# A change to a kernel

A Trainium2 kernel in raw Bass. Each change is traced through the code before it is run; then its result is given, and at the end why.

## The inputs

From the reference program:

~~~python
kernel_name = 'mk_decoder_postln_d1_seqx_r4_cb35d7'
~~~

The reference program's inputs, by name, type and shape:

~~~text
x: float32 [4, 1024, 256]
ctx_1024: float32 [4, 64, 256]
L0_attn_W_in: float32 [512, 256]
L0_attn_conv_w: float32 [256, 1, 5]
L0_attn_conv_b: float32 [256]
L0_attn_a_param: float32 [256]
L0_attn_W_out: float32 [256, 256]
L0_attn_ln_w: float32 [256]
L0_attn_ln_b: float32 [256]
L0_xattn_Wq: float32 [256, 256]
L0_xattn_Wk: float32 [256, 256]
L0_xattn_Wv: float32 [256, 256]
L0_xattn_gru_wih: float32 [768, 256]
L0_xattn_gru_whh: float32 [768, 256]
L0_xattn_gru_bih: float32 [768]
L0_xattn_gru_bhh: float32 [768]
L0_xattn_slot_norm_w: float32 [256]
L0_xattn_input_norm_w: float32 [256]
L0_ffn_gate_w: float32 [8, 256]
L0_ffn_expert_w: float32 [8, 256, 256]
~~~

## The kernel

This version passes the check below. Parts that the changes do not touch are left out, as marked.

~~~python
from contextlib import ExitStack
import concourse.bass as bass
from concourse import mybir
ALU = mybir.AluOpType
ACT = mybir.ActivationFunctionType
F32 = mybir.dt.float32
F32R = mybir.dt.float32r
I32 = mybir.dt.int32
AX_X = mybir.AxisListType.X
P = 128
BANK = 512
EPS_LN = 1e-5
EPS_RMS = 1e-6
EPS_ATTN = 1e-6
B = 4
ITERS = 3
RSQRT_SEED = 0x5F3759DF
PASSES = ((0, 0), (1, 0), (0, 1))
def decoder_layer(nc, x, xT, ctxT, vecs, w_inT, w_outT, wq, wkT, wvT, wihT, whhT, gateT, expertT,
                  lnw, lnb, ident_in, order_in, out, x1_dram):
    TOK, D = x.shape
    M = ctxT.shape[1] // B
    T = TOK // B
    C = D // P
    J = T // BANK
    TJ = BANK // P
    NT = T // P
    G3 = wihT.shape[1]
    E = gateT.shape[1]
# ... lines 30 to 38 left out
    x1_f = x1_dram.rearrange("(p r) d -> p (r d)", p=P).rearrange("p (c b t) -> p c b t", c=C, b=B)
    out_v = out.rearrange("(b t p) d -> p b t d", b=B, p=P)
    xT_v = xT.rearrange("(c p) (b t) -> p c b t", p=P, b=B)
    def chunks(w):
        return w.rearrange("(c p) n -> p c n", p=P)
    root = ExitStack()
    with root:
        def space(stack, side=None):
            def sb(name, shape, dt=F32):
                return stack.enter_context(nc.sbuf_tensor(name, shape, dt, side=side))
            return sb
        def sem(name):
            return root.enter_context(nc.semaphore(name))
        sb = space(root)
        psum = root.enter_context(nc.psum_tensor("psum", [P, 8, BANK], F32))
        slots = [sb("slots_hi", [P, C, B, T], F32R), sb("slots_lo", [P, C, B, T], F32R)]
        full = sb("slots_full", [P, C, B, T])
        gru = sb("gru", [P, 2 * B, BANK])
        vec = sb("vec", [P, C, NV])
        ident = sb("ident", [P, P])
        mean_h = [sb(f"mean_half{h}", [P, P], F32R) for h in range(2)]
        ones_h = sb("ones_halves", [P, P], F32R)
        mean_f = sb("mean_f", [P, P])
# ... lines 62 to 64 left out
        s_hi, s_lo, sq_done, ssum_done = sem("s_hi"), sem("s_lo"), sem("sq_done"), sem("ssum_done")
# ... lines 66 to 131 left out
        fold = [sb2(f"fold{i}", [P, C, B, 2 * M], F32R) for i in range(2)]
# ... lines 133 to 137 left out
        HG = G3 // 2
# ... lines 139 to 148 left out
        GB, VB, OB, TB = 0, 2, 4, 6
# ... lines 150 to 157 left out
        with nc.Block() as block:
# ... lines 159 to 365 left out
            def _(pe):
# ... lines 367 to 400 left out
                def context_square():
# ... lines 402 to 404 left out
                    for c in range(C):
                        last = pe.matmul(psum[:, 0, 0:B * M], mean_f[:], kT[:, c, :], start=c == 0, stop=c == C - 1)
                    last.then_inc(ctx_ms, 1)
                def keys_and_values():
                    pe.wait_ge(ctx_n, C)
                    for banks, w, done in (((1, 2), wk_r, k_mm), ((3, 0), wv_r, v_mm)):
                        for c in range(C):
                            for k in range(C):
                                last = pe.matmul(psum[:, banks[c], 0:B * M], w[:, k, c * P:(c + 1) * P], cx[:, k, :],
                                                 start=k == 0, stop=k == C - 1)
                            last.then_inc(done, 1)
                def folded():
                    pe.wait_ge(k_ev, C)
                    for c in range(C):
                        for k in range(C):
                            last = pe.matmul(psum[:, 1 + c, 0:B * M], wq_r[:, k, c * P:(c + 1) * P], kT[:, k, :],
                                             start=k == 0, stop=k == C - 1)
                        last.then_inc(fold_mm, 1)
                def value_inputs():
# ... lines 424 to 426 left out
                    for b in range(B):
                        for h in range(2):
# ... lines 429 to 432 left out
                            for k in range(C):
                                last = pe.matmul(psum[:, i % 4, 0:HG], vd[:, k, b].rearrange("p h m -> p (h m)"),
# ... lines 435 to 453 left out
            def _(dve):
# ... lines 455 to 512 left out
                def low_parts():
# ... lines 514 to 521 left out
                    for b in range(B):
                        for h in range(2):
                            i = 2 * b + h
                            part = slice(h * HG, (h + 1) * HG)
# ... lines 526 to 528 left out
                def second(b):
                    for j in range(J):
                        if b == B - 1 and j == 1:
                            context_norm()
                        part = res[:, b % 2, tiles(j), :]
# ... lines 534 to 574 left out
        p1.close()
        score_mm, topped, exped, inverted = sem("score_mm"), sem("topped"), sem("exped"), sem("inverted")
        stack_hi, stack_lo, d_mm, d_ln, d_rd = sem("stack_hi"), sem("stack_lo"), sem("d_mm"), sem("d_ln"), sem("d_rd")
        attn_done, at_hi, at_lo = sem("attn_done"), sem("at_hi"), sem("at_lo")
        r_mm, hn_mm, xn_mm, z_mm = sem("r_mm"), sem("hn_mm"), sem("xn_mm"), sem("z_mm")
        r_act, z_act, n_act, t_dve, t2_dve = sem("r_act"), sem("z_act"), sem("n_act"), sem("t_dve"), sem("t2_dve")
# ... lines 581 to 596 stand in the diff
        NB = 2 * J
        def X(u):
            return gru[:, u % 3, :]
        def Z(u):
            return gru[:, 3 + u % 3, :]
        def DF(u):
# ... lines 603 to 608 stand in the diff
            return q // U, (q // C) % J, q % C
        def square_sum(f, m):
            return gru[:, NB * f + m, :] if f < 2 else ssb[:, (NB * f + m) % 2, :]
# ... lines 612 to 617 stand in the diff
                    n = NB * f + m
                    h, j = m // J, m % J
                    pe.wait_ge(ss_lo, n + 1)
                    if m == 0 and f > 0:
                        pe.wait_ge(d_ln, f)
                    for d in range(2):
                        last = pe.matmul(psum[:, S_B + j, :], mean_h[h][:], ssp[d][:, n % 2, :],
                                         start=h == 0 and d == 0, stop=h == 1 and d == 1)
                    last.then_inc(ss_mm, 1)
                def scores(f):
                    pe.wait_ge(s_hi, NB * f + NB)
                    pe.wait_ge(s_lo, NB * f + NB)
                    pe.wait_ge(ss_ln, f + 1)
                    for j in range(J):
                        todo = [(h, c, w, d) for h in range(2) for c in range(C) for w, d in PASSES]
                        for i, (h, c, w, d) in enumerate(todo):
                            b = seq(f, h)
                            last = pe.matmul(psum[:, S_B + j, :], fold[w][:, c, b, :], slots[d][:, c, b, blk(j)],
                                             start=i == 0, stop=i == len(todo) - 1)
                        last.then_inc(score_mm, 1)
                def sums(f):
                    pe.wait_ge(stack_lo, f + 1)
                    for j in range(J):
                        for d in range(2):
                            last = pe.matmul(psum[:, S_B + j, :], ones_h[:], stack[d][:, blk(j)],
                                             start=d == 0, stop=d == 1)
                    last.then_inc(d_mm, 1)
                def unit(k, q, between=None):
# ... lines 646 to 654 left out
                    def run(bank, pairs, start=True, stop=True):
                        for i, (w, d) in enumerate(pairs):
                            last = pe.matmul(psum[:, bank, :], w, d, start=start and i == 0,
# ... lines 658 to 677 left out
                    run(Z_B + u % 2, hidden(1) + update(1)).then_inc(z_mm, 1)
# ... lines 679 to 682 left out
                for m in range(NB):
                    mean_squares(0, m)
                scores(0)
                sums(0)
                mean_squares(1, 0)
                mean_squares(1, 1)
# ... lines 689 to 706 stand in the diff
                    n = NB * f + m
                    act.wait_ge(ssum_done, n + 1)
                    if n > 1:
                        act.wait_ge(ss_mm, n - 1)
                    act.activation(ssp[0][:, n % 2, :], square_sum(f, m), ACT.Copy).then_inc(ss_hi, 1)
                def rms(f):
                    act.wait_ge(ss_mm, NB * f + NB)
                    if f > 0:
                        act.wait_ge(attn_done, f)
                    act.preload_act_table_set("natural_log_exp_and_others")
                    act.activation(pair_banks(inv), psum[:, S_B:S_B + J, :], ACT.Ln,
                                   bias=epsc[:, 0:1]).then_inc(ss_ln, 1)
                    act.wait_ge(ss_ln, f + 1)
                    act.activation(inv[:], inv[:], ACT.Exp, scale=-0.5).then_inc(rstd_done, 1)
                def exponentials(f):
                    act.wait_ge(topped, 2 * f + 2)
                    act.activation(sc[:], sc[:], ACT.Exp, bias=small[:, 1:2],
                                   accum_out=small[:, 2:3]).then_inc(exped, 1)
                def normaliser(f):
                    act.wait_ge(d_mm, f + 1)
                    act.preload_act_table_set("natural_log_exp_and_others")
                    act.activation(pair_banks(inv), psum[:, S_B:S_B + J, :], ACT.Ln,
                                   bias=epsc[:, 1:2]).then_inc(d_ln, 1)
                    act.wait_ge(d_ln, f + 1)
                    act.activation(inv[:], inv[:], ACT.Exp, scale=-1.0).then_inc(d_rd, 1)
                def r_gate(k, q):
                    c, u = q % C, QU * k + q
                    act.wait_ge(r_mm, u + 1)
                    if u > 2:
                        act.wait_ge(s_dve, u - 2)
                    act.activation(X(u), psum[:, R_B + u % 2, :], ACT.Sigmoid,
                                   bias=brz[:, c, 0:1]).then_inc(r_act, 1)
                def n_gate(k, q):
                    c, u = q % C, QU * k + q
                    act.wait_ge(t2_dve, u + 1)
                    act.activation(X(u), X(u), ACT.Tanh, bias=col(c, V_BIH + 2)).then_inc(n_act, 1)
                def z_gate(k, q):
                    c, u = q % C, QU * k + q
                    act.wait_ge(z_mm, u + 1)
                    if u > 2:
                        act.wait_ge(s_dve, u - 2)
                    act.activation(Z(u), psum[:, Z_B + u % 2, :], ACT.Sigmoid,
                                   bias=brz[:, c, 1:2]).then_inc(z_act, 1)
                def squares(k, m):
                    h, j = m // J, m % J
                    act.wait_ge(s_dve, QU * k + C * (m + 1))
                    act.wait_ge(ssum_done, NB * (k + 2) + m)
                    act.activation(sqb[:], full[:, :, seq(k, h), blk(j)], ACT.Square).then_inc(sq_done, 1)
# ... lines 755 to 757 left out
                rms(0)
                ss_high(1, 0)
                ss_high(1, 1)
                exponentials(0)
                normaliser(0)
# ... lines 763 to 770 stand in the diff
                    if prev:
                        squares(k - 1, 3)
                    r_gate(k, 1)
                    if prev:
                        ss_high(k + 1, 3)
# ... lines 776 to 783 stand in the diff
                        squares(k, 0)
                    r_gate(k, 3)
                    if later:
                        ss_high(k + 2, 0)
# ... lines 788 to 795 stand in the diff
                        squares(k, 1)
                    r_gate(k, 5)
                    if later:
                        ss_high(k + 2, 1)
# ... lines 800 to 807 stand in the diff
                        squares(k, 2)
                    r_gate(k, 7)
                    if later:
# ... lines 811 to 816 stand in the diff
                    h, j, c = place(q)
                    u = QU * k + q
                    pool.wait_ge(n_act, u + 1)
                    if u > 1:
                        pool.wait_ge(e_dve, u - 1)
                    pool.tensor_tensor(DF(u), full[:, c, seq(k, h), blk(j)], X(u), ALU.subtract).then_inc(d_pool, 1)
                def add_squares(k, m):
# ... lines 824 to 826 left out
                    pool.wait_ge(ss_lo, n - 1)
                    pool.tensor_tensor(square_sum(f, m), sqb[:, 0, :], sqb[:, 1, :], ALU.add).then_inc(ssum_done, 1)
                def low(k, m, c):
                    h, j = m // J, m % J
                    b = seq(k, h)
                    pool.wait_ge(s_hi, NB * (k + 2) + m + 1)
                    last = pool.tensor_tensor(slots[1][:, c, b, blk(j)], full[:, c, b, blk(j)],
# ... lines 834 to 841 stand in the diff
                        low(k - 1, 3, 0)
                    difference(k, 1)
                    if prev:
                        low(k - 1, 3, 1)
                    for m in range(3):
                        difference(k, 2 * m + 2)
                        if later:
                            add_squares(k, m)
                            low(k, m, 0)
# ... lines 851 to 856 stand in the diff
                    n = NB * f + m
                    dve.wait_ge(ss_hi, n + 1)
                    dve.tensor_tensor(ssp[1][:, n % 2, :], square_sum(f, m), ssp[0][:, n % 2, :].bitcast(F32),
                                      ALU.subtract).then_inc(ss_lo, 1)
                def tops(f):
                    dve.wait_ge(rstd_done, f + 1)
                    dve.wait_ge(score_mm, J * f + J)
                    dve.tensor_tensor_reduce(pair_banks(sc), psum[:, S_B:S_B + J, :], pair_banks(inv), scale=1.0,
                                             scalar=-3.0e38, op0=ALU.mult, op1=ALU.max,
                                             accum_out=small[:, 0:1]).then_inc(topped, 1)
                    dve.wait_ge(topped, 2 * f + 1)
                    dve.tensor_scalar(small[:, 1:2], small[:, 0:1], -1.0, None, ALU.mult).then_inc(topped, 1)
                def weights(f):
                    dve.wait_ge(exped, f + 1)
                    dve.reciprocal(small[:, 3:4], small[:, 2:3]).then_inc(inverted, 1)
                    dve.wait_ge(inverted, f + 1)
                    dve.tensor_scalar(stack[0][:], sc[:], small[:, 3:4], None, ALU.mult).then_inc(stack_hi, 1)
                    dve.wait_ge(stack_hi, f + 1)
                    dve.scalar_tensor_tensor(out=stack[1][:], in0=sc[:], scalar=small[:, 3:4],
                                             in1=stack[0][:].bitcast(F32), op0=ALU.mult,
                                             op1=ALU.subtract).then_inc(stack_lo, 1)
                def attention(f):
# ... lines 879 to 892 left out
                def candidate(k, q):
                    c, u = q % C, QU * k + q
                    dve.wait_ge(r_act, u + 1)
                    dve.wait_ge(hn_mm, u + 1)
                    dve.scalar_tensor_tensor(out=X(u), in0=psum[:, HN_B, :], scalar=col(c, V_BHH + 2), in1=X(u),
                                             op0=ALU.add, op1=ALU.mult).then_inc(t_dve, 1)
                    dve.wait_ge(t_dve, u + 1)
                    dve.wait_ge(xn_mm, u + 1)
                    dve.tensor_tensor(X(u), psum[:, XN_B, :], X(u), ALU.add).then_inc(t2_dve, 1)
# ... lines 902 to 909 left out
                def high(k, m):
                    h, j = m // J, m % J
                    dve.wait_ge(s_dve, QU * k + C * (m + 1))
                    dve.tensor_copy(slots[0][:, :, seq(k, h), blk(j)],
                                    full[:, :, seq(k, h), blk(j)]).then_inc(s_hi, 1)
# ... lines 915 to 918 left out
                tops(0)
                weights(0)
                attention(0)
                ss_low(1, 2)
                ss_low(1, 3)
                def settle(k, q):
# ... lines 925 to 932 stand in the diff
                    candidate(k, 1)
                    settle(k, 0)
                    if prev:
# ... lines 936 to 950 stand in the diff
                    if later:
# ... lines 952 to 988 stand in the diff
        rt = sb5("route_tmp", [P, TJ, E])
        mx = sb5("mx", [P, 2, TJ])
        epsv = sb5("eps_var", [P, 2, TJ])
        yg = sb5("y_group", [P, 2, TJ, D])
        og = sb5("out_group", [P, 2, TJ, D])
        st3 = sb5("st3", [P, TJ, 6])
# ... lines 995 to 1028 stand in the diff
                    sp.dma_start(out_v[:, b, j * TJ:(j + 1) * TJ], og[:, i % 2]).then_inc(out_saved[i % 2], 16)
                for r in range(2):
# ... lines 1031 to 1061 stand in the diff
            @block.scalar
            def _(act):
# ... lines 1064 to 1081 stand in the diff
                    act.wait_ge(ln_done, i + 1)
                    act.activation(rs3[:, i % 2, :], rs3[:, i % 2, :], ACT.Exp, scale=-0.5).then_inc(rs_done, 1)
                def normalise(i):
                    act.wait_ge(nm_done, i + 1)
                    if i > 1:
                        act.wait_ge(out_saved[i % 2], 16 * (i // 2))
                    for t in range(TJ):
# ... lines 1089 to 1101 stand in the diff
                    if i + 1 < NB3:
                        copy_stats(i + 1)
                    if i > 0:
                        normalise(i - 1)
                    if i + 2 < NB3:
                        prepare(i + 2)
                    inverse(i)
# ... lines 1109 to 1130 stand in the diff
                    if i > 1:
                        pe.wait_ge(routed, i - 1)
                    for t in range(TJ):
                        last = pe.transpose(psum[:, SC_B + i % 2, t * NS:(t + 1) * NS],
# ... lines 1135 to 1142 stand in the diff
                            pe.wait_ge(ew_lo, p + 1)
                        else:
# ... lines 1145 to 1164 stand in the diff
                    if i + 1 < NB3:
                        scores(i + 1)
                    expert(i, 1)
                    if i + 1 < NB3:
                        stat_transpose(i + 1)
                    expert(i, 2)
# ... lines 1171 to 1185 stand in the diff
                    rows = psum[:, SC_B + i % 2, 0:TJ * NS].rearrange("p (t n) -> p t n", n=NS)
                    scores = rows[:, :, 0:E]
                    def each(a):
                        return a.rearrange("p (t n) -> p t n", n=1).broadcast_to([P, TJ, E])
                    ranks = order[:].rearrange("p (t n) -> p t n", t=1).broadcast_to([P, TJ, E])
                    dve.wait_ge(stat_T, i + 1)
# ... lines 1192 to 1201 left out
                def combine(i, t):
# ... lines 1203 to 1206 left out
                    for e in range(E):
# ... lines 1208 to 1210 left out
                        part = psum[:, EB + e // 2, (e % 2) * D:(e % 2 + 1) * D]
                        pick = sel[:, i % 2, t, e:e + 1]
                        if e:
                            dve.scalar_tensor_tensor(out=y, in0=part, scalar=pick, in1=y, op0=ALU.mult,
                                                     op1=ALU.add).then_inc(acc, 1)
                        else:
                            dve.tensor_scalar(y, part, pick, None, ALU.mult).then_inc(acc, 1)
                    dve.wait_ge(acc, E * (n + 1))
                    dve.bn_stats(st3[:, t, :], y).then_inc(bn_done, 1)
                def variance(i):
                    dve.wait_ge(bn_done, TJ * (i + 1))
                    for t in range(TJ):
                        dve.bn_aggr(mv3[:, i % 2, t, :], st3[:, t, :]).then_inc(agg, 1)
                    dve.wait_ge(agg, TJ * (i + 1))
                    dve.tensor_tensor(mv3[:, i % 2, :, 1], mv3[:, i % 2, :, 1], epsv[:, i % 2, :],
                                      ALU.add).then_inc(var_done, 1)
                def offset(i):
# ... lines 1228 to 1253 stand in the diff
                        combine(i, t)
                        if t == 0 and i > 0:
                            offset(i - 1)
                        if t == 2 and i + 1 < NB3:
                            choose(i + 1)
# ... lines 1259 to 1264 stand in the diff
           L0_attn_ln_b, L0_xattn_Wq, L0_xattn_Wk, L0_xattn_Wv, L0_xattn_gru_wih, L0_xattn_gru_whh,
           L0_xattn_gru_bih, L0_xattn_gru_bhh, L0_xattn_slot_norm_w, L0_xattn_input_norm_w, L0_ffn_gate_w,
           L0_ffn_expert_w):
# ... lines 1268 to 1303 left out
~~~

## The check

Each version is built for the chip and then run in the instruction-level simulator with its race detector on. The run must end, and the outputs must be finite and agree with the reference within bounds. A version can fail by a data race, a semaphore race, a deadlock, NaN or inf, wrong values, a read of memory that it has not written, or a refusal by the build. The simulator fills memory that was never written with NaN and refuses most reads of bytes that still belong to an earlier tile.

## Change 1, to the kernel above

~~~diff
--- before.py
+++ after.py
@@ -581,16 +581,37 @@
         d_pool, e_dve, s_dve = sem("d_pool"), sem("e_dve"), sem("s_dve")
         ss_hi, ss_lo, ss_mm, ss_ln, rstd_done = (
             sem("ss_hi"), sem("ss_lo"), sem("ss_mm"), sem("ss_ln"), sem("rstd_done"))
+        x1_first = [sem(f"x1_first_{r}") for r in range(2)]
+        x1_in3 = [sem(f"x1_in3_{r}") for r in range(4)]
+        ew_in = [sem(f"ew_in_{q}") for q in range(4)]
+        gw_in, g_zero, g_set, g_mean, g_cent = sem("gw_in"), sem("g_zero"), sem("g_set"), sem("g_mean"), sem("g_cent")
+        g_hi, g_lo = sem("g_hi"), sem("g_lo")
+        ew_id, ew_mean, ew_cent, ew_hi, ew_lo = (
+            sem("ew_id"), sem("ew_mean"), sem("ew_cent"), sem("ew_hi"), sem("ew_lo"))
+        w_add, w_hi, w_lo, w_sq, w_ss = sem("w_add"), sem("w_hi"), sem("w_lo"), sem("w_sq"), sem("w_ss")
+        stat_mm, stat_cp, stat_T, route, routed = (
+            sem("stat_mm"), sem("stat_cp"), sem("stat_T"), sem("route"), sem("routed"))
+        e_mm, acc, bn_done, var_done, ln_done, rs_done = (
+            sem("e_mm"), sem("acc"), sem("bn_done"), sem("var_done"), sem("ln_done"), sem("rs_done"))
+        agg, nm_done, out_ready = sem("agg"), sem("nm_done"), sem("out_ready")
+        out_saved = [sem(f"out_saved_{r}") for r in range(2)]
+        place = ExitStack()
+        sb0 = space(place)
+        wsq = sb0("w_squares", [P, C, BANK])
+        wss = sb0("w_square_sum", [P, 2, BANK])
+        place.close()
         tmp = ExitStack()
         sb4 = space(tmp)
+        ssp = [sb4(f"ss_part{i}", [P, 2, BANK], F32R) for i in range(2)]
         inv = sb4("inv", [P, T])
         sc = sb4("sc", [P, T])
         stack = [sb4(f"stack{i}", [P, T], F32R) for i in range(2)]
         at = [sb4(f"at{i}", [P, T], F32R) for i in range(3)]
-        ssp = [sb4(f"ss_part{i}", [P, 2, BANK], F32R) for i in range(2)]
         ssb = sb4("ss_block", [P, 2, BANK])
         sqb = sb4("sq_block", [P, C, BANK])
         small = sb4("small", [P, 4])
+        sq_w = sb4("sq_w", [P, P])
+        gw_raw = sb4("w_gate_raw", [P, C, E])
         R_B, Z_B, HN_B, XN_B, S_B = 0, 2, 4, 5, 6
         PAIRS = ITERS * 2
         QU = 2 * U
@@ -603,6 +624,21 @@
             return gru[:, 6 + u % 2, :]
         def blk(j):
             return slice(j * BANK, (j + 1) * BANK)
+        LAST = PAIRS - 1
+        EP = E * D // BANK
+        NB3 = J * B
+        ew = [slots[i][:, :, 0:2, :].rearrange("p c b t -> p c (b t)") for i in range(2)]
+        gw = [at[0][:, i * D:(i + 1) * D].rearrange("p (c n) -> p c n", c=C) for i in range(2)]
+        raws = [a[:].rearrange("p (c n) -> p c n", c=C) for a in (inv, sc)]
+        firsts = [sqb[:], ssb[:]]
+        def block_of(i):
+            return i // J, blk(i % J)
+        def piece(q):
+            return slice(q * BANK, (q + 1) * BANK)
+        def parts(i, d):
+            if i == 0:
+                return pair_banks(stack[d])
+            return slots[d][:, :, 2 + (i - 1) // 2 % 2, blk((i - 1) % 2)]
         def seq(k, h):
             return 2 * (k % 2) + h
         def place(q):
@@ -612,6 +648,23 @@
         def pair_banks(t):
             return t[:].rearrange("p (j n) -> p j n", j=J)
         with nc.Block() as block:
+            @block.sync
+            def _(sp):
+                def load_w(q):
+                    sp.dma_start(raws[q % 2], chunks(expertT)[:, :, piece(q)]).then_inc(ew_in[q], 16)
+                sp.dma_start(gw_raw[:], chunks(gateT)).then_inc(gw_in, 16)
+                sp.wait_ge(ssum_done, NB * PAIRS)
+                sp.wait_ge(ss_hi, NB * PAIRS)
+                sp.wait_ge(ss_lo, NB * PAIRS)
+                for i in range(2):
+                    b, cols = block_of(i)
+                    sp.dma_start(firsts[i], x1_f[:, :, b, cols]).then_inc(x1_first[i], 16)
+                sp.wait_ge(at_lo, 2 * PAIRS)
+                load_w(0)
+                load_w(1)
+                for q in range(2, 4):
+                    sp.wait_ge(ew_lo, q - 1)
+                    load_w(q)
             @block.tensor
             def _(pe):
                 def mean_squares(f, m):
@@ -689,18 +742,56 @@
                 def first_squares(f):
                     mean_squares(f, 0)
                     mean_squares(f, 1)
-                for k in range(PAIRS):
-                    more, later = k + 1 < PAIRS, k + 2 < PAIRS
+                def weight_mean(q):
+                    pe.wait_ge(ew_id, C * (q + 1))
+                    if q > 1:
+                        pe.wait_ge(ew_cent, q - 1)
+                        pe.wait_ge(g_cent, 1)
+                    for c in range(C):
+                        last = pe.matmul(psum[:, S_B + q % 2, :], mean_f[:], raws[q % 2][:, c, :],
+                                         start=c == 0, stop=c == C - 1)
+                    last.then_inc(ew_mean, 1)
+                def gate_mean():
+                    pe.wait_ge(gw_in, 16)
+                    pe.wait_ge(ew_cent, 2)
+                    for c in range(C):
+                        last = pe.matmul(psum[:, S_B, 0:E], mean_f[:], gw_raw[:, c, :], start=c == 0, stop=c == C - 1)
+                    last.then_inc(g_mean, 1)
+                def first_scores():
+                    pe.wait_ge(g_lo, 1)
+                    pe.wait_ge(g_set, 1)
+                    pe.wait_ge(ew_cent, 4)
+                    pe.wait_ge(w_lo, 1)
+                    todo = [(gw[w][:, c, :], parts(0, d)[:, c, :]) for c in range(C) for w, d in PASSES]
+                    for n, (w, d) in enumerate(todo):
+                        pe.matmul(psum[:, S_B + 1, :], w, d, start=n == 0, stop=False)
+                    pe.wait_ge(w_ss, 1)
+                    pe.matmul(psum[:, S_B + 1, :], sq_w[:], wss[:, 0, :], start=False, stop=True).then_inc(stat_mm, 1)
+                for k in range(LAST):
+                    later = k + 2 < PAIRS
                     unit(k, 0)
-                    unit(k, 1, {"XN": lambda: mean_squares(k + 1, 2)} if more else None)
-                    unit(k, 2, {"R": lambda: mean_squares(k + 1, 3)} if more else None)
-                    if more:
-                        scores(k + 1)
+                    unit(k, 1, {"XN": lambda: mean_squares(k + 1, 2)})
+                    unit(k, 2, {"R": lambda: mean_squares(k + 1, 3)})
+                    scores(k + 1)
                     unit(k, 3)
                     unit(k, 4)
-                    unit(k, 5, {"XN": lambda: sums(k + 1)} if more else None)
+                    unit(k, 5, {"XN": lambda: sums(k + 1)})
                     unit(k, 6)
                     unit(k, 7, {"R": lambda: first_squares(k + 2)} if later else None)
+                unit(LAST, 0)
+                unit(LAST, 1)
+                pe.wait_ge(d_ln, PAIRS)
+                weight_mean(0)
+                weight_mean(1)
+                unit(LAST, 2)
+                unit(LAST, 3)
+                gate_mean()
+                unit(LAST, 4)
+                unit(LAST, 5, {"XN": lambda: weight_mean(2)})
+                unit(LAST, 6)
+                weight_mean(3)
+                unit(LAST, 7)
+                first_scores()
             @block.scalar
             def _(act):
                 def ss_high(f, m):
@@ -763,8 +854,20 @@
                 ss_high(1, 2)
                 ss_high(1, 3)
                 act.wait_ge(ss_lo, 2 * NB)
-                for k in range(PAIRS):
-                    more, later, prev = k + 1 < PAIRS, k + 2 < PAIRS, 0 < k < PAIRS - 1
+                def weights_hi(q):
+                    act.wait_ge(ew_cent, q + 1)
+                    act.activation(ew[0][:, :, piece(q)], raws[q % 2], ACT.Copy).then_inc(ew_hi, 1)
+                def gate_hi():
+                    act.wait_ge(g_cent, 1)
+                    act.wait_ge(g_zero, 1)
+                    act.activation(gw[0][:, :, 0:E], gw_raw[:], ACT.Copy).then_inc(g_hi, 1)
+                def first_block():
+                    b, cols = block_of(0)
+                    act.wait_ge(w_add, 1)
+                    act.activation(parts(0, 0), full[:, :, b, cols], ACT.Copy).then_inc(w_hi, 1)
+                    act.activation(wsq[:], full[:, :, b, cols], ACT.Square).then_inc(w_sq, 1)
+                for k in range(LAST):
+                    later, prev = k + 2 < PAIRS, k > 0
                     r_gate(k, 0)
                     n_gate(k, 0)
                     z_gate(k, 0)
@@ -776,8 +879,7 @@
                     n_gate(k, 1)
                     z_gate(k, 1)
                     r_gate(k, 2)
-                    if more:
-                        rms(k + 1)
+                    rms(k + 1)
                     n_gate(k, 2)
                     z_gate(k, 2)
                     if later:
@@ -788,8 +890,7 @@
                     n_gate(k, 3)
                     z_gate(k, 3)
                     r_gate(k, 4)
-                    if more:
-                        exponentials(k + 1)
+                    exponentials(k + 1)
                     n_gate(k, 4)
                     z_gate(k, 4)
                     if later:
@@ -800,8 +901,7 @@
                     n_gate(k, 5)
                     z_gate(k, 5)
                     r_gate(k, 6)
-                    if more:
-                        normaliser(k + 1)
+                    normaliser(k + 1)
                     n_gate(k, 6)
                     z_gate(k, 6)
                     if later:
@@ -811,6 +911,23 @@
                         ss_high(k + 2, 2)
                     n_gate(k, 7)
                     z_gate(k, 7)
+                for q in range(QU):
+                    r_gate(LAST, q)
+                    if q == 3:
+                        act.wait_ge(z_mm, QU * LAST)
+                        weights_hi(0)
+                    if q == 4:
+                        weights_hi(1)
+                    if q == 5:
+                        gate_hi()
+                        act.wait_ge(d_mm, PAIRS)
+                        act.wait_ge(ss_mm, NB * PAIRS)
+                        first_block()
+                    if q == 7:
+                        weights_hi(2)
+                    n_gate(LAST, q)
+                    z_gate(LAST, q)
+                weights_hi(3)
             @block.gpsimd
             def _(pool):
                 def difference(k, q):
@@ -834,8 +951,32 @@
                                               slots[0][:, c, b, blk(j)].bitcast(F32), ALU.subtract)
                     if c == C - 1:
                         last.then_inc(s_lo, 1)
-                for k in range(PAIRS):
-                    later, prev = k + 2 < PAIRS, 0 < k < PAIRS - 1
+                def add_ident(q):
+                    pool.wait_ge(ew_in[q], 16)
+                    for c in range(C):
+                        part = raws[q % 2][:, c, :].rearrange("p (e d) -> p e d", d=D)[:, :, c * P:(c + 1) * P]
+                        eye = ident[:].rearrange("p (a n) -> p a n", a=1).broadcast_to([P, 2, P])
+                        pool.tensor_tensor(part, part, eye, ALU.add).then_inc(ew_id, 1)
+                def weights_lo(q):
+                    pool.wait_ge(ew_hi, q + 1)
+                    pool.tensor_tensor(ew[1][:, :, piece(q)], raws[q % 2],
+                                       ew[0][:, :, piece(q)].bitcast(F32), ALU.subtract).then_inc(ew_lo, 1)
+                def add_x1(i):
+                    b, cols = block_of(i)
+                    pool.wait_ge(x1_first[i], 16)
+                    pool.wait_ge(s_dve, QU * (LAST - 1) + C * (i + 1))
+                    pool.tensor_tensor(full[:, :, b, cols], full[:, :, b, cols], firsts[i],
+                                       ALU.add).then_inc(w_add, 1)
+                def first_low():
+                    b, cols = block_of(0)
+                    pool.wait_ge(w_hi, 1)
+                    pool.tensor_tensor(parts(0, 1), full[:, :, b, cols], parts(0, 0).bitcast(F32),
+                                       ALU.subtract).then_inc(w_lo, 1)
+                def first_square_sum():
+                    pool.wait_ge(w_sq, 1)
+                    pool.tensor_tensor(wss[:, 0, :], wsq[:, 0, :], wsq[:, 1, :], ALU.add).then_inc(w_ss, 1)
+                for k in range(LAST):
+                    later, prev = k + 2 < PAIRS, k > 0
                     difference(k, 0)
                     if prev:
                         add_squares(k - 1, 3)
@@ -851,6 +992,26 @@
                         difference(k, 2 * m + 3)
                         if later:
                             low(k, m, 1)
+                difference(LAST, 0)
+                add_ident(0)
+                difference(LAST, 1)
+                add_ident(1)
+                difference(LAST, 2)
+                add_x1(0)
+                difference(LAST, 3)
+                weights_lo(0)
+                difference(LAST, 4)
+                add_ident(2)
+                weights_lo(1)
+                difference(LAST, 5)
+                first_low()
+                difference(LAST, 6)
+                add_ident(3)
+                first_square_sum()
+                difference(LAST, 7)
+                weights_lo(2)
+                weights_lo(3)
+                add_x1(1)
             @block.vector
             def _(dve):
                 def ss_low(f, m):
@@ -925,8 +1086,28 @@
                     mix(k, q)
                     if q % C == C - 1 and k + 2 < PAIRS:
                         high(k, q // C)
-                for k in range(PAIRS):
-                    more, later, prev = k + 1 < PAIRS, k + 2 < PAIRS, 0 < k < PAIRS - 1
+                def clear_gate():
+                    dve.wait_ge(z_mm, QU * LAST)
+                    for i in range(2):
+                        dve.memset(gw[i].bitcast(F32), 0.0)
+                    dve.memset(sq_w[:], 0.0).then_inc(g_zero, 1)
+                    dve.wait_ge(g_zero, 1)
+                    dve.memset(gw[0][:, :, E:E + 1].bitcast(F32), 1.0 / D)
+                    dve.memset(sq_w[:, E + 1:E + 2], 1.0 / D).then_inc(g_set, 1)
+                def centre(q):
+                    dve.wait_ge(ew_mean, q + 1)
+                    mean = psum[:, S_B + q % 2, :].rearrange("p (a n) -> p a n", a=1).broadcast_to([P, C, BANK])
+                    dve.tensor_tensor(raws[q % 2], raws[q % 2], mean, ALU.subtract).then_inc(ew_cent, 1)
+                def gate_centre():
+                    dve.wait_ge(g_mean, 1)
+                    gm = psum[:, S_B, 0:E].rearrange("p (a n) -> p a n", a=1).broadcast_to([P, C, E])
+                    dve.tensor_tensor(gw_raw[:], gw_raw[:], gm, ALU.subtract).then_inc(g_cent, 1)
+                def gate_low():
+                    dve.wait_ge(g_hi, 1)
+                    dve.tensor_tensor(gw[1][:, :, 0:E], gw_raw[:], gw[0][:, :, 0:E].bitcast(F32),
+                                      ALU.subtract).then_inc(g_lo, 1)
+                for k in range(LAST):
+                    later, prev = k + 2 < PAIRS, k > 0
                     candidate(k, 0)
                     if k > 0:
                         settle(k - 1, QU - 1)
@@ -936,15 +1117,13 @@
                         ss_low(k + 1, 3)
                     candidate(k, 2)
                     settle(k, 1)
-                    if more:
-                        tops(k + 1)
+                    tops(k + 1)
                     candidate(k, 3)
                     settle(k, 2)
                     if later:
                         ss_low(k + 2, 0)
                     candidate(k, 4)
-                    if more:
-                        weights(k + 1)
+                    weights(k + 1)
                     settle(k, 3)
                     candidate(k, 5)
                     settle(k, 4)
@@ -952,37 +1131,29 @@
                         ss_low(k + 2, 1)
                     candidate(k, 6)
                     settle(k, 5)
-                    if more:
-                        attention(k + 1)
+                    attention(k + 1)
                     candidate(k, 7)
                     settle(k, 6)
                     if later:
                         ss_low(k + 2, 2)
-                settle(PAIRS - 1, QU - 1)
-        tmp.close()
+                candidate(LAST, 0)
+                settle(LAST - 1, QU - 1)
+                clear_gate()
+                for q in range(1, QU):
+                    candidate(LAST, q)
+                    settle(LAST, q - 1)
+                    if q in (2, 3):
+                        centre(q - 2)
+                    if q == 4:
+                        gate_centre()
+                    if q == 6:
+                        gate_low()
+                        centre(2)
+                settle(LAST, QU - 1)
+                centre(3)
         p2.close()
-        x1_in3 = [sem(f"x1_in3_{r}") for r in range(4)]
-        ew_in = [sem(f"ew_in_{q}") for q in range(4)]
-        gw_in, g_zero, g_set, g_mean, g_cent = sem("gw_in"), sem("g_zero"), sem("g_set"), sem("g_mean"), sem("g_cent")
-        g_hi, g_lo = sem("g_hi"), sem("g_lo")
-        ew_id, ew_mean, ew_cent, ew_hi, ew_lo = (
-            sem("ew_id"), sem("ew_mean"), sem("ew_cent"), sem("ew_hi"), sem("ew_lo"))
-        w_add, w_hi, w_lo, w_sq, w_ss = sem("w_add"), sem("w_hi"), sem("w_lo"), sem("w_sq"), sem("w_ss")
-        stat_mm, stat_cp, stat_T, route, routed = (
-            sem("stat_mm"), sem("stat_cp"), sem("stat_T"), sem("route"), sem("routed"))
-        e_mm, acc, bn_done, var_done, ln_done, rs_done = (
-            sem("e_mm"), sem("acc"), sem("bn_done"), sem("var_done"), sem("ln_done"), sem("rs_done"))
-        agg, nm_done, out_ready = sem("agg"), sem("nm_done"), sem("out_ready")
-        out_saved = [sem(f"out_saved_{r}") for r in range(2)]
         p3 = ExitStack()
-        sb5 = space(p3)
-        ew = [sb5(f"w_expert{i}", [P, C, E * D], F32R) for i in range(2)]
-        ew_raw = sb5("w_expert_raw", [P, C, E * D])
-        gw = [sb5(f"w_gate{i}", [P, C, P], F32R) for i in range(2)]
-        gw_raw = sb5("w_gate_raw", [P, C, E])
-        sq_w = sb5("sq_w", [P, P])
-        wsq = sb5("w_squares", [P, C, BANK])
-        wss = sb5("w_square_sum", [P, 2, BANK])
+        sb5 = space(p3, "right")
         NS = 16
         stat = sb5("stat_rows", [NS, 2, BANK])
         sel = sb5("sel", [P, 2, TJ, E])
@@ -995,34 +1166,20 @@
         mv3 = sb5("mv3", [P, 2, TJ, 2])
         rs3 = sb5("rs3", [P, 2, TJ])
         nm3 = sb5("nm3", [P, 2, TJ])
-        EP = E * D // BANK
-        NB3 = J * B
         ST_B, SC_B, EB = 0, 2, 4
         x1b = gru[:].rearrange("p (r c) n -> p r c n", c=C)
-        def block_of(i):
-            return i // J, blk(i % J)
-        def piece(q):
-            return slice(q * BANK, (q + 1) * BANK)
+        def stat_bank(i):
+            return ST_B + i % 2 if i else S_B + 1
         with nc.Block() as block:
             @block.sync
             def _(sp):
-                def load_w(q):
-                    sp.dma_start(ew_raw[:, :, piece(q)], chunks(expertT)[:, :, piece(q)]).then_inc(ew_in[q], 16)
                 def load_x1(i):
                     b, cols = block_of(i)
-                    sp.dma_start(x1b[:, i % 4], x1_f[:, :, b, cols]).then_inc(x1_in3[i % 4], 16)
-                load_w(0)
-                load_x1(0)
-                load_w(1)
-                sp.dma_start(gw_raw[:], chunks(gateT)).then_inc(gw_in, 16)
-                load_w(2)
-                load_w(3)
-                for i in range(1, 4):
+                    sp.dma_start(x1b[:, (i - 2) % 4], x1_f[:, :, b, cols]).then_inc(x1_in3[(i - 2) % 4], 16)
+                for i in range(2, NB3):
+                    if i >= 6:
+                        sp.wait_ge(w_add, i - 3)
                     load_x1(i)
-                for i in range(NB3):
-                    if i + 4 < NB3:
-                        sp.wait_ge(w_add, i + 1)
-                        load_x1(i + 4)
                 for i in range(NB3):
                     b, j = i // J, i % J
                     sp.wait_ge(out_ready, TJ * (i + 1))
@@ -1031,31 +1188,21 @@
                     sp.wait_ge(out_saved[r], 16 * NB3 // 2)
             @block.gpsimd
             def _(pool):
-                def add_ident(q):
-                    pool.wait_ge(ew_in[q], 16)
-                    for c in range(C):
-                        part = ew_raw[:, c, piece(q)].rearrange("p (e d) -> p e d", d=D)[:, :, c * P:(c + 1) * P]
-                        eye = ident[:].rearrange("p (a n) -> p a n", a=1).broadcast_to([P, 2, P])
-                        pool.tensor_tensor(part, part, eye, ALU.add).then_inc(ew_id, 1)
                 def add_x1(i):
                     b, cols = block_of(i)
-                    pool.wait_ge(x1_in3[i % 4], 16 * (i // 4 + 1))
-                    pool.tensor_tensor(full[:, :, b, cols], full[:, :, b, cols], x1b[:, i % 4],
+                    pool.wait_ge(x1_in3[(i - 2) % 4], 16 * ((i - 2) // 4 + 1))
+                    pool.tensor_tensor(full[:, :, b, cols], full[:, :, b, cols], x1b[:, (i - 2) % 4],
                                        ALU.add).then_inc(w_add, 1)
                 def low(i):
                     b, cols = block_of(i)
                     pool.wait_ge(w_hi, i + 1)
-                    pool.tensor_tensor(slots[1][:, :, b, cols], full[:, :, b, cols],
-                                       slots[0][:, :, b, cols].bitcast(F32), ALU.subtract).then_inc(w_lo, 1)
+                    pool.tensor_tensor(parts(i, 1), full[:, :, b, cols], parts(i, 0).bitcast(F32),
+                                       ALU.subtract).then_inc(w_lo, 1)
                     pool.wait_ge(w_sq, i + 1)
                     if i > 1:
                         pool.wait_ge(stat_mm, i - 1)
                     pool.tensor_tensor(wss[:, i % 2, :], wsq[:, 0, :], wsq[:, 1, :], ALU.add).then_inc(w_ss, 1)
-                add_ident(0)
-                add_x1(0)
-                for q in range(1, 4):
-                    add_ident(q)
-                for i in range(NB3):
+                for i in range(1, NB3):
                     low(i)
                     if i + 1 < NB3:
                         add_x1(i + 1)
@@ -1064,18 +1211,16 @@
                 def prepare(i):
                     b, cols = block_of(i)
                     act.wait_ge(w_add, i + 1)
-                    act.activation(slots[0][:, :, b, cols], full[:, :, b, cols], ACT.Copy).then_inc(w_hi, 1)
-                    if i > 0:
-                        act.wait_ge(w_ss, i)
+                    if i > 4:
+                        act.wait_ge(e_mm, EP * TJ * (i - 3))
+                    act.activation(parts(i, 0), full[:, :, b, cols], ACT.Copy).then_inc(w_hi, 1)
+                    act.wait_ge(w_ss, i)
                     act.activation(wsq[:], full[:, :, b, cols], ACT.Square).then_inc(w_sq, 1)
-                def weights_hi(q):
-                    act.wait_ge(ew_cent, q + 1)
-                    act.activation(ew[0][:, :, piece(q)], ew_raw[:, :, piece(q)], ACT.Copy).then_inc(ew_hi, 1)
                 def copy_stats(i):
                     act.wait_ge(stat_mm, i + 1)
                     if i > 1:
                         act.wait_ge(stat_T, i - 1)
-                    act.activation(stat[:, i % 2, :], psum[0:NS, ST_B + i % 2, :], ACT.Copy).then_inc(stat_cp, 1)
+                    act.activation(stat[:, i % 2, :], psum[0:NS, stat_bank(i), :], ACT.Copy).then_inc(stat_cp, 1)
                 def inverse(i):
                     act.wait_ge(var_done, i + 1)
                     act.activation(rs3[:, i % 2, :], mv3[:, i % 2, :, 1], ACT.Ln).then_inc(ln_done, 1)
@@ -1089,13 +1234,6 @@
                         act.activation(og[:, i % 2, t, :], yg[:, i % 2, t, :], ACT.Identity,
                                        bias=nm3[:, i % 2, t:t + 1], scale=rs3[:, i % 2, t:t + 1]).then_inc(out_ready, 1)
                 act.preload_act_table_set("natural_log_exp_and_others")
-                prepare(0)
-                weights_hi(0)
-                act.wait_ge(g_cent, 1)
-                act.wait_ge(g_zero, 1)
-                act.activation(gw[0][:, :, 0:E], gw_raw[:], ACT.Copy).then_inc(g_hi, 1)
-                for q in range(1, 4):
-                    weights_hi(q)
                 copy_stats(0)
                 prepare(1)
                 for i in range(NB3):
@@ -1109,22 +1247,15 @@
                 normalise(NB3 - 1)
             @block.tensor
             def _(pe):
-                def weight_mean(q):
-                    pe.wait_ge(ew_id, C * (q + 1))
-                    for c in range(C):
-                        last = pe.matmul(psum[:, EB + q, :], mean_f[:], ew_raw[:, c, piece(q)],
-                                         start=c == 0, stop=c == C - 1)
-                    last.then_inc(ew_mean, 1)
                 def scores(i):
-                    b, cols = block_of(i)
                     pe.wait_ge(w_lo, i + 1)
                     pe.wait_ge(w_ss, i + 1)
-                    if i > 1:
+                    if i > 2:
                         pe.wait_ge(stat_cp, i - 1)
-                    todo = [(gw[w][:, c, :], slots[d][:, c, b, cols]) for c in range(C) for w, d in PASSES]
+                    todo = [(gw[w][:, c, :], parts(i, d)[:, c, :]) for c in range(C) for w, d in PASSES]
                     for n, (w, d) in enumerate(todo):
-                        pe.matmul(psum[:, ST_B + i % 2, :], w, d, start=n == 0, stop=False)
-                    pe.matmul(psum[:, ST_B + i % 2, :], sq_w[:], wss[:, i % 2, :],
+                        pe.matmul(psum[:, stat_bank(i), :], w, d, start=n == 0, stop=False)
+                    pe.matmul(psum[:, stat_bank(i), :], sq_w[:], wss[:, i % 2, :],
                               start=False, stop=True).then_inc(stat_mm, 1)
                 def stat_transpose(i):
                     pe.wait_ge(stat_cp, i + 1)
@@ -1135,8 +1266,7 @@
                                             stat[:, i % 2, t * P:(t + 1) * P], ident[0:NS, 0:NS])
                     last.then_inc(stat_T, 1)
                 def expert(i, t):
-                    b = i // J
-                    cols = slice((i % J) * BANK + t * P, (i % J) * BANK + (t + 1) * P)
+                    cols = slice(t * P, (t + 1) * P)
                     n = TJ * i + t
                     for p in range(EP):
                         if n == 0:
@@ -1145,20 +1275,9 @@
                             pe.wait_ge(acc, E * (n - 1) + 2 * p + 2)
                         todo = [(c, w, d) for c in range(C) for w, d in PASSES]
                         for m, (c, w, d) in enumerate(todo):
-                            last = pe.matmul(psum[:, EB + p, :], slots[d][:, c, b, cols],
+                            last = pe.matmul(psum[:, EB + p, :], parts(i, d)[:, c, cols],
                                              ew[w][:, c, piece(p)], start=m == 0, stop=m == len(todo) - 1)
                         last.then_inc(e_mm, 1)
-                weight_mean(0)
-                weight_mean(1)
-                pe.wait_ge(gw_in, 16)
-                for c in range(C):
-                    last = pe.matmul(psum[:, SC_B, 0:E], mean_f[:], gw_raw[:, c, :], start=c == 0, stop=c == C - 1)
-                last.then_inc(g_mean, 1)
-                weight_mean(2)
-                weight_mean(3)
-                pe.wait_ge(g_lo, 1)
-                pe.wait_ge(g_set, 1)
-                scores(0)
                 stat_transpose(0)
                 for i in range(NB3):
                     expert(i, 0)
@@ -1171,15 +1290,6 @@
                     expert(i, 3)
             @block.vector
             def _(dve):
-                def centre(q):
-                    dve.wait_ge(ew_mean, q + 1)
-                    mean = psum[:, EB + q, :].rearrange("p (a n) -> p a n", a=1).broadcast_to([P, C, BANK])
-                    dve.tensor_tensor(ew_raw[:, :, piece(q)], ew_raw[:, :, piece(q)], mean,
-                                      ALU.subtract).then_inc(ew_cent, 1)
-                def weights_lo(q):
-                    dve.wait_ge(ew_hi, q + 1)
-                    dve.tensor_tensor(ew[1][:, :, piece(q)], ew_raw[:, :, piece(q)],
-                                      ew[0][:, :, piece(q)].bitcast(F32), ALU.subtract).then_inc(ew_lo, 1)
                 def choose(i):
                     link = Chain(dve, route, 8 * i)
                     v, s, r = mx[:, 0, :], sel[:, i % 2], rt
@@ -1228,26 +1338,6 @@
                     dve.wait_ge(rs_done, i + 1)
                     dve.scalar_tensor_tensor(out=nm3[:, i % 2, :], in0=mv3[:, i % 2, :, 0], scalar=-1.0,
                                              in1=rs3[:, i % 2, :], op0=ALU.mult, op1=ALU.mult).then_inc(nm_done, 1)
-                for i in range(2):
-                    last = dve.memset(gw[i][:].bitcast(F32), 0.0)
-                last = dve.memset(sq_w[:], 0.0)
-                last.then_inc(g_zero, 1)
-                dve.wait_ge(g_zero, 1)
-                dve.memset(gw[0][:, :, E:E + 1].bitcast(F32), 1.0 / D)
-                dve.memset(sq_w[:, E + 1:E + 2], 1.0 / D).then_inc(g_set, 1)
-                centre(0)
-                centre(1)
-                weights_lo(0)
-                dve.wait_ge(g_mean, 1)
-                gm = psum[:, SC_B, 0:E].rearrange("p (a n) -> p a n", a=1).broadcast_to([P, C, E])
-                dve.tensor_tensor(gw_raw[:], gw_raw[:], gm, ALU.subtract).then_inc(g_cent, 1)
-                centre(2)
-                centre(3)
-                dve.wait_ge(g_hi, 1)
-                dve.tensor_tensor(gw[1][:, :, 0:E], gw_raw[:], gw[0][:, :, 0:E].bitcast(F32),
-                                  ALU.subtract).then_inc(g_lo, 1)
-                for q in range(1, 4):
-                    weights_lo(q)
                 choose(0)
                 for i in range(NB3):
                     for t in range(TJ):
@@ -1259,6 +1349,7 @@
                     variance(i)
                 offset(NB3 - 1)
         p3.close()
+        tmp.close()
 _NAMES = ['x', 'xT', 'ctxT', 'vecs', 'w_inT', 'w_outT', 'wq', 'wkT', 'wvT', 'wihT', 'whhT', 'gateT', 'expertT',
           'lnw', 'lnb', 'ident', 'order']
 def kernel(x, ctx_1024, L0_attn_W_in, L0_attn_conv_w, L0_attn_conv_b, L0_attn_a_param, L0_attn_W_out, L0_attn_ln_w,
~~~

### Trace

1. Hunks in order.
- Setup: phase-three semaphores move up and `x1_first` is new; `wsq`/`wss` are allocated in `place`, which closes at once; `ssp` becomes the first tile of `tmp`; `sq_w` and `gw_raw` join `tmp`.
- Views: `ew` over `slots[..., 0:2, :]`, `gw` over `at[0]`, `raws` over `inv`/`sc`, `firsts` over `sqb`/`ssb`, `parts(0)` over `stack`.
- Phase two: a new SP stream. On every engine the loop stops at LAST, and the last pair is unrolled with weight preparation in banks 6 and 7.
- Phase three: that preparation is removed, `p3` goes to the right side, `x1b` is indexed by `(i-2)%4`, and `stat_bank(0)` is 7.
- `tmp.close()` moves to the end.

2. Numbers. C=2, J=2, TJ=4, and the four weight pieces give E=8. Then NB=4, QU=8, PAIRS=6, LAST=5, EP=4, NB3=8. `ew` is 2·1024=2048 columns=E·D, as needed. `raws` and `stack` are 1024 = 2·512. `gw` takes 512 of the 1024 columns of `at[0]`.

3. Do the counts survive `prev = k > 0` with `range(LAST)`? The old `0 < k < PAIRS-1` also gave k=1..4. `add_squares` runs 16 times and earlier work gives 8, so `ssum_done` reaches 24. `ss_hi`, `ss_lo` and `ss_mm` also end at 24, so the SP waits on `NB * PAIRS` can be met.

4. `wsq` and `wss` share bytes with `ssp[0]` and `ssp[1]`: each is 4 KiB, allocated first from the same base. Is `wsq` written while `ssp` is still read? `first_block` follows `act.wait_ge(ss_mm, NB * PAIRS)`, and each `mean_squares` waits `ss_lo`, which in turn follows the ACT write. `wss` is written after `w_sq`. All `ssp` use is finished by then. The local name `place` is rebound to a function only after `place.close()`.

5. `firsts`: the DMA into `sqb`/`ssb` waits `ssum_done`, `ss_hi` and `ss_lo` at 24, which covers the sum's reads of `sqb` and both split reads of `ssb`. `add_x1(0)` waits `s_dve` ≥ 8·4+2=34, the settling of pair 4's m=0, which is b=0 and first half. `add_x1(1)` waits 36. No pair-4 squares or high copies exist (k+2<6 fails), so nothing else reads those columns.

6. `raws`: `load_w(0)` and `load_w(1)` follow `at_lo` ≥ 12. The body of `attention` is left out. The new wait counts two increments per pair. Whether `inv` or `sc` has a later read cannot be seen. `load_w(2)` waits `ew_lo` ≥ 1: `weights_lo(0)` follows `ew_hi`, that follows `ew_cent`, and that follows `ew_mean`, so every user of piece 0 is done. Piece 3 is alike with `ew_lo` ≥ 2.

7. `gw` on `at[0]`: does the memset destroy attention data for pair 5? `at` has three tiles and its index lines are left out, so which tiles pair 5 uses is not shown. For pair 4, `dve.wait_ge(z_mm, 40)` plus the earlier `candidate(4, 7)` waits on `hn_mm` and `xn_mm` show its matmuls finished, even if XN is issued after Z. The wait fits alternating buffers, but the printed lines do not prove it.

8. `ew` in slots b=0,1: LAST is odd, so `seq(5, h)` is 2,3. `weights_hi(0)` waits `z_mm` ≥ 40 and `ew_cent`; the latter follows DVE's pair-4 candidates. `weights_lo` follows `ew_hi`. No live state is overwritten.

9. `stack` as `parts(0)`: `first_block` waits `d_mm` ≥ 6, so the `sums(5)` matmuls are done. Could `attention(5)` still read it? `gate_hi` waits `g_cent`, which DVE signals after `candidate(5, 4)`; that needs pair-5 matmuls fed by the attention output. Ordered.

10. Banks 6 and 7. `pe.wait_ge(d_ln, PAIRS)` ends the ACT read. Means 0 and 1 write 6 and 7. `gate_mean` reuses 6 after `ew_cent` ≥ 2. `weight_mean(2)` waits `ew_cent` ≥ 1 and `g_cent` ≥ 1, so `gate_centre` has read bank 6. `weight_mean(3)` waits `ew_cent` ≥ 2. `first_scores` takes bank 7 after `ew_cent` ≥ 4. The Trainium skill's PSUM page warns that two engines in one bank and quadrant collide even at different addresses; each of these waits covers the whole bank.

11. Is there a cycle in the last pair?
- PE stops at `weight_mean(1)` for `ew_id` ≥ 4, so pool must pass `difference(5,1)`. That needs n_act 42, from candidate 1, from unit 1, already issued. Its `e_dve` 40 comes from `settle(4,7)`.
- DVE `centre(0)` and `centre(1)` then run at q=2,3. `gate_mean` gets `ew_cent` 2 before unit 4.
- ACT at q=3 needs `ew_cent` 1, given at DVE q=2, independent of ACT q=3.
- Unit 5 holds XN for `weight_mean(2)`: `ew_id` 6 needs `difference(5,4)` and piece 2, which needs `ew_lo` 1, placed before it on pool. `g_cent` comes at DVE q=4.

12. The rest of that pair. `first_low` needs `w_hi` from ACT q=5, whose waits (`g_cent`, `w_add` 1, `d_mm`) are earlier work. `weight_mean(3)` needs `add_ident(3)` after `difference(5,6)`, and unit 6 precedes it; piece 3 needs `ew_lo` 2, already issued on pool. `centre(2)` at DVE q=6 releases `weights_hi(2)` at ACT q=7 before `n_gate(7)`. `centre(3)`, `weights_hi(3)`, `weights_lo(3)` and `first_scores` drain in turn. No ring forms.

13. Same-tile orders in the gate: `gate_hi` waits `g_zero`; the 1/D column E is disjoint from 0:E. `gate_low` waits `g_hi`. `first_scores` waits `g_lo`, `g_set`, `w_lo` and `w_ss`. Pool touches SBUF only, and matmul dtypes stay paired: F32 means and `sq_w`, F32R parts.

14. Phase three, reused parts: i=1..4 occupy (2,0), (2,1), (3,0), (3,1), and i=5 returns to (2,0). `prepare(5)` waits `e_mm` ≥ 4·4·2=32, so experts 0 and 1 are done. i=7 waits 64, covering block 3. `x1b`: load 6 reuses block 2's slot after `w_add` ≥ 3, and load 7 after 4.

15. Phase three, statistics. Expert(0) piece 3 writes bank 7 where statistics 0 lie, but `stat_transpose(0)` first waits `stat_cp` ≥ 1. `scores(2)` is the first use of bank 0, and `scores(3)` waits `stat_cp` ≥ 2 for bank 1. `prepare(1)` waits `w_ss` ≥ 1 before rewriting `wsq`; `low(2)` waits `stat_mm` ≥ 1 for `wss[0]`.

16. Space: `tmp` grows by 512+64 bytes, `place` is transient, and `p3` shrinks to about 21 KiB. The sides of `p1` and `p2` are left out. Closing `p2` before `tmp` is in stack order only if they lie on different sides, as `space(p3, "right")` suggests.

17. Weighing: no printed line shows a fault. The riskiest new access is the `gw` memset on `at[0]` while pair 5 still uses attention tiles, guarded by `z_mm` ≥ 40 with its buffer choice unseen. After that come the close order and the `at_lo` bound. The forecast is a pass.

Verdict before the run: it passes the check (chance of passing: 77 in 100).

### Result

The version passed the check. It also gave the right result on a Trainium2 chip.

## Why change 1 passed

A near version read memory that it had not written, or went out of bounds:

~~~text
RuntimeError: Attempt to read data for sbuf tensor fold1 (id: 38) accessed memory that's potentially conflicting with
  - out_group (line 48, 
~~~

From that version to this one:

~~~diff
--- before.py
+++ after.py
@@ -629,5 +629,5 @@
         NB3 = J * B
         ew = [slots[i][:, :, 0:2, :].rearrange("p c b t -> p c (b t)") for i in range(2)]
-        gw = [fold[i][:, :, 0, :] for i in range(2)]
+        gw = [at[0][:, i * D:(i + 1) * D].rearrange("p (c n) -> p c n", c=C) for i in range(2)]
         raws = [a[:].rearrange("p (c n) -> p c n", c=C) for a in (inv, sc)]
         firsts = [sqb[:], ssb[:]]
@@ -1088,5 +1088,5 @@
                         high(k, q // C)
                 def clear_gate():
-                    dve.wait_ge(score_mm, J * PAIRS)
+                    dve.wait_ge(z_mm, QU * LAST)
                     for i in range(2):
                         dve.memset(gw[i].bitcast(F32), 0.0)
~~~

The easiest place to break was the home of the gate weights. `first_scores` uses `gw` in phase two, but `scores(i)` in phase three still reads `gw[w][:, c, :]` for blocks 1 to 7. In between, `p2.close()` releases its tiles, by the names the `sb2` ones and so `fold` (the line that makes `sb2` is left out), and `p3` allocates `out_group`.

The line that keeps it right is `gw = [at[0][:, i * D:(i + 1) * D]...`. `at` belongs to `tmp`, and `tmp.close()` now stands after `p3.close()`, so no phase-three tile receives those bytes.

The near version used `gw = [fold[i][:, :, 0, :] ...]`. Its message refuses a read of `fold1` as potentially conflicting with `out_group`. The reader is likely a phase-three `scores`, since `gw[1]` was `fold1`; the message does not name the instruction. The rule, that most reads through a released tile are refused once another tile has since written its bytes, is inferred from the message and the stated check. It fits the version that passed: `wsq` and `wss` are released tiles too, but they are written again after the last use of `ssp` and before they are read.

The guard moved with the view. `score_mm` at 12 covered the last readers of `fold`; `dve.wait_ge(z_mm, QU * LAST)`, at 40, puts the clearing of `at[0]` after pair 4's units. Which `at` tiles pair 5 uses is left out. On a chip, `og` writes could likely overwrite gate weights still needed in the near version; not run.

The trace in hindsight. The forecast was right. Step 7 came closest: it tested the `z_mm` wait of 40 for `at[0]`, which step 17 called the riskiest new access, but neither step asked whether the bytes outlive `p2`. Step 16 touched the close order without noting that phase three still reads `gw` and that `tmp` stays open for it. Steps 6, 7 and 16 rested on left-out lines: the body of `attention`, the use of `at`, and the stack sides. The passes settle that the build accepts the close order and that the run met no fault from the `at[0]` clearing; the unseen code is still not shown.

To carry over. When a change moves work ahead of a phase boundary and borrows an old tile for its result, check that the tile's stack stays open until the last read after the boundary, and that the wait before overwriting covers that tile's own last readers.
